# A change to a kernel

A Trainium2 kernel in raw Bass. Each change is traced through the code before it is run; then its result is given, and at the end why.

## The inputs

From the reference program:

~~~python
kernel_name = 'mk_dlrm_tower_d1_rec_r8_151c11'
~~~

The reference program's inputs, by name, type and shape:

~~~text
r_dense_t: float32 [512, 256]
ids: int32 [512, 26]
tbl_0: float32 [12500, 64]
tbl_1: float32 [1000, 64]
tbl_2: float32 [12500, 64]
tbl_3: float32 [1000, 64]
tbl_4: float32 [1000, 64]
tbl_5: float32 [125000, 64]
tbl_6: float32 [125000, 64]
tbl_7: float32 [12500, 64]
tbl_8: float32 [125000, 64]
tbl_9: float32 [12500, 64]
tbl_10: float32 [1000, 64]
tbl_11: float32 [1250, 64]
tbl_12: float32 [1000, 64]
tbl_13: float32 [12500, 64]
tbl_14: float32 [1250, 64]
tbl_15: float32 [1000, 64]
tbl_16: float32 [12500, 64]
tbl_17: float32 [1000, 64]
tbl_18: float32 [1250, 64]
tbl_19: float32 [1000, 64]
tbl_20: float32 [1000, 64]
tbl_21: float32 [1000, 64]
tbl_22: float32 [1000, 64]
tbl_23: float32 [12500, 64]
tbl_24: float32 [12500, 64]
tbl_25: float32 [1000, 64]
W_top1: float32 [768, 512]
b_top1: float32 [512]
W_top2: float32 [512, 256]
b_top2: float32 [256]
W_top3: float32 [256, 1]
L0_rec_Wd: float32 [128, 256]
L0_rec_gd: float32 [128]
L0_rec_bd: float32 [128]
L0_rec_Ws: float32 [128, 64]
L0_rec_gs: float32 [128]
L0_rec_bs: float32 [128]
L0_rec_Wsi: float32 [32, 26]
L0_rec_gsi: float32 [32]
L0_rec_bsi: float32 [32]
L0_rec_Wl: float32 [512, 528]
L0_rec_gl: float32 [512]
L0_rec_bl: float32 [512]
~~~

## The kernel

This version passes the check below. Parts that the changes do not touch are left out, as marked.

~~~python
from contextlib import ExitStack
import numpy as np
import concourse.bass as bass
from concourse import mybir
VOCAB = [12500, 1000, 12500, 1000, 1000, 125000, 125000, 12500, 125000, 12500, 1000, 1250, 1000,
         12500, 1250, 1000, 12500, 1000, 1250, 1000, 1000, 1000, 1000, 12500, 12500, 1000]
B, NF, D, E, PJ = 512, len(VOCAB), 64, 128, 32
DENSE, UO, USED, H1, H2 = 256, 512, 384, 512, 256
P = 128
NBLK = B // P
HALF = P // 2
NPAIR = HALF * NF // P
US = 512 // PJ
UNITS = HALF // US
NU = NBLK * UNITS
NCOL = PJ + 2
QG = PJ // 4
# ... lines 18 to 21 left out
COLS = [("bq", QG), ("gq", QG), ("bp", 1), ("gp", 1), ("bs", 1), ("gd", 1), ("bd", 1),
        ("gl", USED // P), ("bl", USED // P), ("b1", H1 // P), ("b2", H2 // P), ("w3", H2 // P)]
# ... lines 24 to 29 left out
def build(nc, tables, index, consts, small, ws_t, gs_row, wsi_rows, dense_t, wd_t, wl, wlx, w1, w2, out):
    F32, I32 = mybir.dt.float32, mybir.dt.int32
    ALU, ACT, AX = mybir.AluOpType, mybir.ActivationFunctionType, mybir.AxisListType
    with ExitStack() as ctx:
        def sb(name, shape, dt=F32):
            return ctx.enter_context(nc.sbuf_tensor(name, shape, dt))
        def sem(name):
            return ctx.enter_context(nc.semaphore(name))
        def bank(name):
            return ctx.enter_context(nc.psum_tensor(name, [P, 512], F32))
        zscr = nc.dram_tensor("zscr", (2, UNITS, P, ZF), F32, kind="Internal").ap()
        idx_in = sb("idx_in", [P, 2, NBLK * NPAIR * 2], I32)
        idx = sb("idx", [P, NBLK * NPAIR * 2], I32)
# ... lines 43 to 45 left out
        gs_sb = sb("gs_sb", [P, E])
# ... lines 47 to 49 left out
        wl_sb = sb("wl_sb", [P, QG, UO])
        wlx_sb = sb("wlx_sb", [PJ, UO])
        w1_sb = sb("w1_sb", [P, (USED + DENSE) // P, H1])
        w2_sb = sb("w2_sb", [P, H1 // P, H2])
        ident = const[:, 0:P]
        mask = const[:, P:P + NPAIR * SPAN].rearrange("p (c k) -> p c k", k=SPAN)
        eye = const[:, P + NPAIR * SPAN:P + NPAIR * SPAN + PJ]
        col = {}
        n = 0
        for name, width in COLS:
            col[name] = cols[:, n:n + width]
            n += width
        eps = sb("eps", [P, 1])
        ones = sb("ones", [P, P])
        wsm = sb("wsm", [P, 2])
        wsc = sb("wsc", [P, E])
        wscg = sb("wscg", [P, E])
        wsce = sb("wsce", [P, P])
        gbd = sb("gbd", [P, P])
        wsim = sb("wsim", [P, 2, NPAIR])
        wsic = sb("wsic", [P, NPAIR, PJ])
        wexp = sb("wexp", [P, NPAIR, SPAN, PJ])
        bias = sb("bias", [P, PJ])
        gg = sb("gg", [P, QG])
        wg = sb("wg", [P, QG, UO])
# ... lines 75 to 84 stand in the diff
        xstat = sb("xstat", [P, NBLK, 6])
        xmv = sb("xmv", [P, NBLK, 2])
        xsd = sb("xsd", [P, NBLK])
        xrs = sb("xrs", [P, NBLK])
        xn = sb("xn", [P, NBLK, E])
        xT = sb("xT", [P, B])
        xsum = sb("xsum", [P, B])
        rows = sb("rows", [P, NBLK * NPAIR, 2 * D])
# ... lines 93 to 95 left out
        esd = sb("esd", [P, 8])
# ... lines 97 to 99 left out
        t1 = sb("t1", [P, 2, 2, US, PJ])
        t2 = sb("t2", [P, 2, US, PJ])
        tss = sb("tss", [P, 2, US])
        tsd = sb("tsd", [P, 2, US])
        trs = sb("trs", [P, 2, US])
        T = sb("T", [P, 2, 2, HALF, NCOL])
# ... lines 106 to 113 stand in the diff
        znT = sb("znT", [P, USED // P, P])
        h1 = sb("h1", [P, H1 // P, P])
        h2 = sb("h2", [P, H2 // P, P])
        ysb = sb("ysb", [1, B])
        pA = [bank("pA0"), bank("pA1")]
# ... lines 119 to 124 stand in the diff
        ld_wl = [sem(f"ld_wl{i}") for i in range(QG // 2)]
        idx_ready, fills_ready, wsc_ready, wsic_ready, wexp_ready = map(
            sem, ["idx_ready", "fills_ready", "wsc_ready", "wsic_ready", "wexp_ready"])
# ... lines 128 to 135 stand in the diff
            sem, ["r_done", "r_sb", "g_done", "e_mul", "e_sum", "e_var", "e_std", "e_rs", "s_sb"])
        v_done, v_sb, y_done, t1_sb, t_sq, t_var, t_std, t_rs, t_sb, xcol_sb, xrow_sb = map(
# ... lines 138 to 151 stand in the diff
            return NPAIR * k + pairs[0], len(pairs)
        def block_at(step, lag):
            k, m = divmod(step - lag, UNITS)
            return k if m == 0 and 0 <= k < LAST else None
        def tile_T(n):
            k, m = divmod(n, UNITS)
            return T[:, k % 2, :, US * m:US * (m + 1), :]
        @block.sync
        def _(sp):
            for dst, src, done in [(idx_in[:], index, ld_index), (ws_sb[:], ws_t, ld_ws), (const[:], consts, ld_const),
                                   (wsi_sb[:], wsi_rows, ld_wsi), (gs_sb[:], gs_row, ld_gs), (cols[:], small, ld_cols),
                                   (wd_sb[:], wd_t, ld_wd), (dense_sb[:], dense_t, ld_dense), (wlx_sb[:], wlx, ld_wlx)]:
                sp.dma_start(dst, src).then_inc(done, 16)
            for q in range(0, QG, 2):
                sp.dma_start(wl_sb[:, q:q + 2, :], wl[:, q:q + 2, :]).then_inc(ld_wl[q // 2], 16)
            sp.wait_ge(r_done, 1)
            for c in range((USED + DENSE) // P):
                first = P * c if P * c < USED else P * c + UO - USED
                sp.dma_start(w1_sb[:, c, :], w1[first:first + P, :]).then_inc(ld_w1, 16)
            sp.wait_ge(r_done, 2)
            sp.dma_start(w2_sb[:], w2.rearrange("(c p) n -> p c n", p=P)).then_inc(ld_w2, 16)
            for n in range(NU - 1):
                k, m = divmod(n, UNITS)
# ... lines 175 to 178 left out
                if m == UNITS - 1 or n == NU - 2:
# ... lines 180 to 182 left out
                    if k:
                        sp.wait_ge(u_done, k)
                    src = zscr[k % 2].rearrange("m (s p) f -> p (m s) f", p=PJ)[:, 0:4 * units]
                    for r in range(4):
                        sp.dma_start(zr[PJ * r:PJ * (r + 1), 0:4 * units],
                                     src[:, :, QG * G8 * r:QG * G8 * (r + 1)]).then_inc(zr_sb, 16)
                    for r in range(2):
                        sp.dma_start(z9[PJ * r:PJ * (r + 1), 0:4 * units],
                                     src[:, :, G8 * (PJ + r):G8 * (PJ + r + 1)]).then_inc(zr_sb, 16)
            sp.wait_ge(o_sb, NBLK)
            sp.dma_start(out, ysb[:]).then_inc(out_done, 16)
            sp.wait_ge(out_done, 16)
        @block.gpsimd
        def _(pool):
            pool.wait_ge(idx_ready, 1)
            for n in range(NU):
                first, count = unit_rows(n)
                for j in range(first, first + count):
                    for h in range(2):
                        pool.indirect_dma_start(
                            out=rows[:, j, h * D:(h + 1) * D], out_offset=None, in_=tables,
                            in_offset=bass.IndirectOffsetOnAxis(ap=idx[:, 2 * j + h:2 * j + h + 1], axis=0),
                        ).then_inc(gathered[n], 16)
        @block.tensor
        def _(pe):
            mm = nc.tensor.matmul
            NK = (USED + DENSE) // P
            def transposes(n):
                first, count = unit_rows(n)
                if n >= 2:
                    pe.wait_ge(e_mul, n - 1)
                pe.wait_ge(gathered[n], 32 * count)
                for j in range(count):
                    got = nc.tensor.transpose(pA[n % 2][:, P * j:P * (j + 1)], rows[:, first + j, :], ident)
                got.then_inc(r_done, 1)
            def gram(n):
                _, count = unit_rows(n)
                pe.wait_ge(r_sb, n + 1)
                for j in range(count):
                    got = mm(pA[n % 2][:, P * j:P * (j + 1)], rowsT[:, n % 2, j, :], gbd[:], start=True, stop=True)
                got.then_inc(g_done, 1)
            def mix(n):
                m = n % UNITS
                pairs = unit_pairs(m)
                pe.wait_ge(s_sb, n + 1)
                if n:
                    pe.wait_ge(v_sb, n)
                for i, j in enumerate(pairs):
                    lo, hi = chunk_samples(j)
                    for u in range(lo // US, hi // US + 1):
                        a, z = max(lo, US * u), min(hi, US * (u + 1) - 1)
                        first = j == (US * NF * u) // P
                        for h in range(2):
                            got = mm(pV[(n - m + u) % 2][D * h:D * (h + 1), PJ * (a - US * u):PJ * (z + 1 - US * u)],
                                     srow[:, n % 2, i, D * h:D * (h + 1)], wexp[:, j, a - lo:z + 1 - lo, :],
                                     start=first, stop=j == last_pair(u), skip_group_check=True)
                got.then_inc(v_done, 1)
            def embed(n):
                pe.wait_ge(v_sb, n + 1)
                for h in range(2):
                    if n:
                        pe.wait_ge(t1_sb, 2 * (n - 1) + h + 1)
                    mm(pT[h][:], wscg[D * h:D * (h + 1), :], vsb[D * h:D * (h + 1), n % 2, :],
                       start=True, stop=True).then_inc(y_done, 1)
            def interact(n):
                k = n // UNITS
                t = tile_T(n)
                pe.wait_ge(t_sb, 2 * (n + 1))
                pe.wait_ge(xcol_sb, k + 1)
                if n:
                    pe.wait_ge(zs_sb, n)
                for g in range(G8):
                    for s in range(4):
                        h, i = s // 2, 2 * g + s % 2
                        got = mm(pZ[PJ * s:PJ * (s + 1), NCOL * g:NCOL * (g + 1)], t[:, h, i, 0:PJ], t[:, h, i, :],
                                 start=True, stop=True)
# ... lines 259 to 265 stand in the diff
                    if k == 0:
                        pe.wait_ge(w_ready, QG)
                        pe.wait_ge(w9_ready, 1)
                    if k == LAST:
                        pe.wait_ge(zc_dve, 1)
# ... lines 271 to 312 stand in the diff
                    got = mm(pU[32:64, :], beye[:, q, :], wl_sb[:, q, :], start=q == 0, stop=q == QG - 1)
                if part[-1] == QG - 1:
                    got.then_inc(wb_done, 1)
            def single_rows():
                pe.wait_ge(ld_wlx, 16)
                pe.wait_ge(wb_sb, 1)
                mm(pU[64:65, :], col["bp"][0:32, :], wlx_sb[:], start=True, stop=True)
                mm(pU[96:97, :], bp64[32:64, :], wbraw[32:64, :], start=True, stop=True).then_inc(wrow_done, 1)
            def hidden_bias():
                pe.wait_ge(ld_w1, 16 * NK)
                pe.wait_ge(w9_ready, 1)
                for m in range(H1 // P):
                    for c in range(USED // P):
# ... lines 326 to 331 stand in the diff
            pe.wait_ge(wsic_ready, 1)
            pe.wait_ge(fills_ready, 1)
            mm(pZ[:, 0:PJ], ones[0:NF, :], wsic[0:NF, 0, :], start=True, stop=True).then_inc(bias_done, 1)
            pe.wait_ge(wt_sb, 1)
            mm(pA[1][:, 0:D], wsce[:], wsce[:, 0:D], start=True, stop=True).then_inc(gm_done, 1)
            pe.wait_ge(ld_dense, 16)
            pe.wait_ge(ld_wd, 16)
            for b in range(NBLK):
                for c in range(DENSE // P):
# ... lines 341 to 363 stand in the diff
                    s_rows(range(4, QG))
                if n == 3:
                    single_rows()
                if n == 4:
                    hidden_bias()
                if (k := block_at(n, U0)) is not None:
                    upper(k, range(0, 4))
# ... lines 371 to 391 stand in the diff
        def _(act):
            a = nc.scalar
            def turned_rows(n):
                _, count = unit_rows(n)
                if n >= 2:
                    act.wait_ge(g_done, n - 1)
                act.wait_ge(r_done, n + 1)
                a.copy(rowsT[:, n % 2, 0:count, :],
                       pA[n % 2][:, 0:P * count].rearrange("p (j r) -> p j r", r=P)).then_inc(r_sb, 1)
            def row_deviation(n):
                _, count = unit_rows(n)
                act.wait_ge(e_var, n + 1)
                a.activation(esd[:, 0:2 * count], evar[:, 1, 0:2 * count], ACT.Sqrt, bias=eps[:], scale=1.0).then_inc(e_std, 1)
            def mixed(n):
                if n >= 2:
                    act.wait_ge(y_done, 2 * (n - 1))
                act.wait_ge(v_done, n + 1)
                a.copy(vsb[:, n % 2, :], pV[n % 2][:]).then_inc(v_sb, 1)
            def squares(n):
                for h in range(2):
                    act.wait_ge(t1_sb, 2 * n + h + 1)
                    a.activation(t2[:, h], t1[:, n % 2, h], ACT.Square).then_inc(t_sq, 1)
            def deviations(n):
                for h in range(2):
                    act.wait_ge(t_var, 2 * n + h + 1)
                    a.activation(tsd[:, h], tss[:, h], ACT.Sqrt, bias=eps[:], scale=1.0 / PJ).then_inc(t_std, 1)
            def interactions(n):
                act.wait_ge(z_done, n + 1)
                if n >= 2:
                    act.wait_ge(zw[n % 2], 16 * (n // 2))
                got = pZ[:, 0:ZF].rearrange("p (g q) -> p g q", q=NCOL)
                a.copy(zs[:, n % 2, 0:PJ * G8].rearrange("p (r g i) -> p g r i", g=G8, i=QG),
                       got[:, :, 0:PJ].rearrange("p g (r i) -> p g r i", i=QG))
                a.copy(zs[:, n % 2, PJ * G8:].rearrange("p (q g) -> p g q", g=G8), got[:, :, PJ:]).then_inc(zs_sb, 1)
            def x_columns(k):
                if k >= 2:
                    act.wait_ge(z_done, UNITS * (k - 1))
                for h in range(2):
                    src = xT[:, P * k:P * (k + 1)].rearrange("e (m h b g) -> e h m g b", m=UNITS, h=2, b=2)[:, h]
                    got = a.copy(T[:, k % 2, h, :, PJ].rearrange("e (m g b) -> e m g b", m=UNITS, b=2), src)
                got.then_inc(xcol_sb, 1)
            def x_row(k):
# ... lines 434 to 471 stand in the diff
                    for s in range(4):
# ... lines 473 to 528 stand in the diff
            answered(LAST)
        @block.vector
        def _(dve):
            v = nc.vector
            n_setup = [0]
            def then(ins):
                n_setup[0] += 1
                ins.then_inc(setup, 1)
                dve.wait_ge(setup, n_setup[0])
            def row_variance(n):
                first, count = unit_rows(n)
                dve.wait_ge(g_done, n + 1)
                v.tensor_tensor(prod[:, 0:count, :], pA[n % 2][:, 0:P * count].rearrange("p (j r) -> p j r", r=P),
                                rows[:, first:first + count, :], ALU.mult).then_inc(e_mul, 1)
                dve.wait_ge(e_mul, n + 1)
                v.tensor_reduce(out=evar[:, 0, 0:2 * count], in_=prod[:, 0:count, :].rearrange("p j (h d) -> p (j h) d", d=D),
                                op=ALU.add, axis=AX.X).then_inc(e_sum, 1)
                dve.wait_ge(e_sum, n + 1)
                v.tensor_scalar(evar[:, 1, 0:2 * count], evar[:, 0, 0:2 * count], 0.0, None, ALU.max).then_inc(e_var, 1)
            def scaled_rows(n):
                first, count = unit_rows(n)
                dve.wait_ge(e_std, n + 1)
                v.reciprocal(ers[:, 0:2 * count], esd[:, 0:2 * count]).then_inc(e_rs, 1)
                dve.wait_ge(e_rs, n + 1)
                if n >= 2:
                    dve.wait_ge(v_done, n - 1)
                v.tensor_tensor(srow[:, n % 2, 0:count, :].rearrange("p j (h d) -> p (j h) d", d=D),
                                rows[:, first:first + count, :].rearrange("p j (h d) -> p (j h) d", d=D),
                                ers[:, 0:2 * count].unsqueeze(2).to_broadcast([P, 2 * count, D]), ALU.mult).then_inc(s_sb, 1)
            def biased(n):
                if n >= 2:
                    dve.wait_ge(t_sb, 2 * (n - 1))
                for h in range(2):
                    dve.wait_ge(y_done, 2 * n + h + 1)
                    v.tensor_tensor(t1[:, n % 2, h], pT[h][:].rearrange("p (a b) -> p a b", b=PJ),
                                    bias[:].unsqueeze(1).to_broadcast([P, US, PJ]), ALU.add).then_inc(t1_sb, 1)
            def variances(n):
                for h in range(2):
                    dve.wait_ge(t_sq, 2 * n + h + 1)
                    v.tensor_reduce(out=tss[:, h], in_=t2[:, h], op=ALU.add, axis=AX.X).then_inc(t_var, 1)
            def normalised(n):
                if n >= 2 * UNITS:
                    dve.wait_ge(z_done, n - 2 * UNITS + 1)
                for h in range(2):
                    dve.wait_ge(t_std, 2 * n + h + 1)
                    v.reciprocal(trs[:, h], tsd[:, h]).then_inc(t_rs, 1)
# ... lines 575 to 583 stand in the diff
                dve.wait_ge(u_done, k)
                for r in range(r1):
                    for s in range(4):
                        v.tensor_copy(zr[PJ * r:PJ * (r + 1), 4 * m + s, :],
                                      zs[PJ * s:PJ * (s + 1), n % 2, QG * G8 * r:QG * G8 * (r + 1)])
                for r in range(2):
                    for s in range(4):
                        got = v.tensor_copy(z9[PJ * r:PJ * (r + 1), 4 * m + s, :],
                                            zs[PJ * s:PJ * (s + 1), n % 2, G8 * (PJ + r):G8 * (PJ + r + 1)])
                got.then_inc(zc_dve, 1)
            def columns():
                dve.wait_ge(ld_cols, 16)
                dve.wait_ge(bias_done, 1)
                v.tensor_scalar(bias[:], pZ[:, 0:PJ], col["bs"], None, ALU.mult).then_inc(bias_sb, 1)
# ... lines 598 to 611 stand in the diff
                v.tensor_scalar(w9[32:64, :], pU[32:64, :], col["gp"][32:64, :], None, ALU.mult)
                dve.wait_ge(ld_wlx, 16)
                v.tensor_scalar(w9[0:32, :], wlx_sb[:], col["gp"][0:32, :], None, ALU.mult)
# ... lines 615 to 624 stand in the diff
                    got = v.tensor_scalar(w1g[:, c, :], w1_sb[:, c, :], col["gl"][:, c:c + 1], None, ALU.mult)
                got.then_inc(w1_ready, 1)
            def hidden_bias():
                dve.wait_ge(b1_done, 1)
                v.tensor_tensor(b1p[:], pU[:, 0:H1 // P], col["b1"], ALU.add).then_inc(b1_ready, 1)
            v.memset(eps[:], EPS)
            v.memset(ones[:], 1.0).then_inc(fills_ready, 1)
            dve.wait_ge(ld_index, 16)
            v.tensor_tensor(idx[:], idx_in[:, 0, :], idx_in[:, 1, :], ALU.add).then_inc(idx_ready, 1)
            dve.wait_ge(ld_ws, 16)
            then(v.tensor_reduce(out=wsm[:, 0:1], in_=ws_sb[:], op=ALU.add, axis=AX.X))
            then(v.tensor_scalar(wsm[:, 1:2], wsm[:, 0:1], 1.0 / E, None, ALU.mult))
            n_setup[0] += 1
            v.tensor_scalar(wsc[:], ws_sb[:], wsm[:, 1:2], None, ALU.subtract).then_inc(setup, 1)
            dve.wait_ge(setup, n_setup[0])
            v.memset(gbd[:], 0.0).then_inc(wsc_ready, 1)
            dve.wait_ge(ld_wsi, 16)
            then(v.tensor_reduce(out=wsim[:, 0, :], in_=wsi_sb[:], op=ALU.add, axis=AX.X))
# ... lines 643 to 655 stand in the diff
                got = v.tensor_tensor(wexp[:, c], wsic[:, c, :].unsqueeze(1).to_broadcast([P, SPAN, PJ]),
                                      mask[:, c, :].unsqueeze(2).to_broadcast([P, SPAN, PJ]), ALU.mult)
            got.then_inc(wexp_ready, 1)
            dve.wait_ge(x_done, 1)
            for b in range(NBLK):
                got = v.bn_stats(xstat[:, b, :], pU[:, E * b:E * (b + 1)])
            then(got)
# ... lines 663 to 685 stand in the diff
                if n == 3:
                    single_rows()
# ... lines 688 to 702 stand in the diff
    first_row = np.concatenate([[0], np.cumsum(VOCAB)[:-1]]).astype(np.int32)
    r = np.arange(P * NPAIR)
    t, n = r // NF, r % NF
    half = np.arange(2)[:, None]
    sample = 2 * US * (t // US) + G8 * (2 * half + t % 2) + t % US // 2
    ids = a["ids"].reshape(NBLK, P, NF)[:, sample, n[None, :]].reshape(NBLK, 2, NPAIR, P)
    ids = ids.transpose(3, 0, 2, 1).reshape(P, NBLK * NPAIR * 2)
    offs = np.broadcast_to(first_row[n].reshape(NPAIR, P).T[:, None, :, None],
                           (P, NBLK, NPAIR, 2)).reshape(P, NBLK * NPAIR * 2)
    index = np.stack([ids, offs], axis=1).astype(np.int32)
# ... lines 713 to 717 left out
    consts = np.concatenate([np.eye(P, dtype=np.float32), mask.reshape(P, -1), eye], axis=1)
    gsi, bsi = a["L0_rec_gsi"], a["L0_rec_bsi"]
    parts = {
        "bq": np.repeat(bsi.reshape(4, QG), PJ, axis=0), "gq": np.repeat(gsi.reshape(4, QG), PJ, axis=0),
        "bp": np.tile(bsi, 4)[:, None], "gp": np.tile(gsi, 4)[:, None],
        "bs": a["L0_rec_bs"][:, None],
        "gd": a["L0_rec_gd"][:, None], "bd": a["L0_rec_bd"][:, None],
        "gl": a["L0_rec_gl"][:USED].reshape(-1, P).T, "bl": a["L0_rec_bl"][:USED].reshape(-1, P).T,
        "b1": a["b_top1"].reshape(-1, P).T, "b2": a["b_top2"].reshape(-1, P).T,
        "w3": a["W_top3"].reshape(-1, P).T,
    }
    small = np.concatenate([parts[name] for name, _ in COLS], axis=1)
    ws_t = np.tile(a["L0_rec_Ws"].T, (2, 1))
    gs_row = np.broadcast_to(a["L0_rec_gs"][None, :], (P, E))
    wsi_rows = a["L0_rec_Wsi"].T[n].reshape(NPAIR, P, PJ).transpose(1, 0, 2)
    dense_t = a["r_dense_t"].T.reshape(DENSE // P, P, B).transpose(1, 0, 2)
    wd_t = a["L0_rec_Wd"].T.reshape(DENSE // P, P, E).transpose(1, 0, 2)
# ... lines 735 to 738 left out
    wl_t = np.concatenate([a["L0_rec_Wl"].T, np.zeros((1, UO), np.float32)], axis=0)
    wl = wl_t[pair.reshape(PJ, 4, QG).transpose(1, 0, 2)].reshape(P, QG, UO)
# ... lines 741 to 756 left out
~~~

## The check

Each version is built for the chip and then run in the instruction-level simulator with its race detector on. The run must end, and the outputs must be finite and agree with the reference within bounds. A version can fail by a data race, a semaphore race, a deadlock, NaN or inf, wrong values, a read of memory that it has not written, or a refusal by the build. The simulator fills memory that was never written with NaN and refuses most reads of bytes that still belong to an earlier tile. The race detector takes semaphore waits and drains, with what follows from them, as order. Queue order serves between TensorE's matmuls and transposes, except in the row-tile case below; on another engine it does not order a compute instruction's write after an earlier compute instruction's read, whatever the distance. It also counts as data races, when nothing orders them, two engines on one PSUM bank and 32-partition quadrant, reads included; two matmuls from different row tiles of one tiling mode into one bank and quadrant; and two Pool instructions in which different Q7 cores both read or both write the same 16 partitions, the cores being counted from each operand's start partition. A wait on an engine's compute instruction covers its earlier compute instructions. Most reads of SBUF or PSUM bytes last written under another tensor's name are refused, padding included.

## Change 1, to the kernel above

~~~diff
--- before.py
+++ after.py
@@ -75,10 +75,6 @@
         beye = sb("beye", [P, QG, PJ])
         bp64 = sb("bp64", [P, 1])
         w9 = sb("w9", [P, UO])
-        w9c = sb("w9c", [P, UO])
-        wlm = sb("wlm", [P, 2, QG])
-        wljunk = sb("wljunk", [P, 2, UO])
-        w9m = sb("w9m", [P, 2])
         wbraw = sb("wbraw", [P, UO])
         w1g = sb("w1g", [P, USED // P, H1])
         b1p = sb("b1p", [P, H1 // P])
@@ -106,8 +102,8 @@
         zs = sb("zs", [P, 2, ZF])
         zr = sb("zr", [P, 4 * UNITS, G8 * QG])
         z9 = sb("z9", [P, 4 * UNITS, G8])
-        ujunk = sb("ujunk", [P, UO])
-        uss = sb("uss", [P, 1])
+        ustat = sb("ustat", [P, 6])
+        umv = sb("umv", [P, 2])
         usd = sb("usd", [P, 1])
         urs = sb("urs", [P, 1])
         un = sb("un", [P, USED])
@@ -119,6 +115,14 @@
         pV = [bank("pV0"), bank("pV1")]
         pT = [bank("pT0"), bank("pT1")]
         pZ, pU = bank("pZ"), bank("pU")
+        def upper_bank(k):
+            return pA[0] if k == NBLK - 1 else pU
+        def turn_bank(k):
+            return pA[1] if k == NBLK - 1 else pU
+        def hidden_bank(k):
+            return pV[0] if k == NBLK - 1 else pU
+        def answer_bank(k):
+            return pV[1] if k == NBLK - 1 else pU
         ld_index, ld_const, ld_cols, ld_ws, ld_gs, ld_wsi = map(
             sem, ["ld_index", "ld_const", "ld_cols", "ld_ws", "ld_gs", "ld_wsi"])
         ld_dense, ld_wd, ld_wlx, ld_w1, ld_w2 = map(sem, ["ld_dense", "ld_wd", "ld_wlx", "ld_w1", "ld_w2"])
@@ -128,8 +132,8 @@
         wt_done, wt_sb, gm_done, gbd_ready = map(sem, ["wt_done", "wt_sb", "gm_done", "gbd_ready"])
         x_done, x_var, x_std, x_norm = map(sem, ["x_done", "x_var", "x_std", "x_norm"])
         xT_done, xT_sb, xsum_done, xsum_sb = map(sem, ["xT_done", "xT_sb", "xsum_done", "xsum_sb"])
-        bias_done, bias_sb, beye_ready, wb_done, wb_sb, wrow_done, w9_ready, w_ready = map(
-            sem, ["bias_done", "bias_sb", "beye_ready", "wb_done", "wb_sb", "wrow_done", "w9_ready", "w_ready"])
+        bias_done, bias_sb, beye_ready, wb_done, wb_sb, wrow_done, w9_ready, w_ready, gg_ready = map(
+            sem, ["bias_done", "bias_sb", "beye_ready", "wb_done", "wb_sb", "wrow_done", "w9_ready", "w_ready", "gg_ready"])
         w1_ready, b1_done, b1_ready = map(sem, ["w1_ready", "b1_done", "b1_ready"])
         gathered = [sem(f"gathered{i}") for i in range(NU)]
         r_done, r_sb, g_done, e_mul, e_sum, e_var, e_std, e_rs, s_sb = map(
@@ -138,14 +142,13 @@
             sem, ["v_done", "v_sb", "y_done", "t1_sb", "t_sq", "t_var", "t_std", "t_rs", "t_sb", "xcol_sb", "xrow_sb"])
         z_done, zs_sb, zr_sb, zc_dve, zc_act = map(sem, ["z_done", "zs_sb", "zr_sb", "zc_dve", "zc_act"])
         zw = [sem("zw0"), sem("zw1")]
-        u_done, u_sq, u_std, u_rs, u_sb = map(sem, ["u_done", "u_sq", "u_std", "u_rs", "u_sb"])
+        u_done, u_var, u_std, u_sb = map(sem, ["u_done", "u_var", "u_std", "u_sb"])
         zT_done, zT_sb, h1_done, h1_sb, h2_done, h2_sb, o_done, o_sb, out_done = map(
             sem, ["zT_done", "zT_sb", "h1_done", "h1_sb", "h2_done", "h2_sb", "o_done", "o_sb", "out_done"])
-        wlm_sum = sem("wlm_sum")
         setup = sem("setup")
         block = ctx.enter_context(nc.Block())
         LAST = NBLK - 1
-        U0, U1, MLP, TOP = UNITS + 2, UNITS + 3, UNITS + 4, UNITS + 5
+        U0, U1, MLP, TOP = UNITS + 3, UNITS + 4, UNITS + 5, UNITS + 6
         def unit_rows(n):
             k, m = divmod(n, UNITS)
             pairs = unit_pairs(m)
@@ -259,7 +262,7 @@
                 got.then_inc(z_done, 1)
             def upper(k, part):
                 if part[0] == 0:
-                    if k:
+                    if k and k != LAST:
                         pe.wait_ge(o_sb, k)
                     pe.wait_ge(zr_sb, 16 * 6 * (k + 1))
                     pe.wait_ge(xrow_sb, k + 1)
@@ -271,42 +274,54 @@
                         pe.wait_ge(zc_act, 1)
                 for q in part:
                     if q < QG:
-                        mm(pU[:], zr[:].rearrange("p a (g i) -> p (a g) i", i=QG)[:, :, q], wg[:, q, :], start=q == 0, stop=False)
+                        mm(upper_bank(k)[:], zr[:].rearrange("p a (g i) -> p (a g) i", i=QG)[:, :, q], wg[:, q, :], start=q == 0, stop=False)
                     else:
-                        mm(pU[:], z9[:].rearrange("p a g -> p (a g)"), w9c[:], start=False, stop=True).then_inc(u_done, 1)
+                        mm(upper_bank(k)[:], z9[:].rearrange("p a g -> p (a g)"), w9[:], start=False, stop=True).then_inc(u_done, 1)
             def turn(k):
                 pe.wait_ge(u_sb, k + 1)
                 for c in range(USED // P):
-                    got = nc.tensor.transpose(pU[:, P * c:P * (c + 1)], un[:, P * c:P * (c + 1)], ident)
+                    got = nc.tensor.transpose(turn_bank(k)[:, P * c:P * (c + 1)], un[:, P * c:P * (c + 1)], ident)
                 got.then_inc(zT_done, 1)
-            def hidden1(k):
-                pe.wait_ge(zT_sb, k + 1)
+            def hidden1(k, part):
+                if k != LAST or part[0] == 0:
+                    pe.wait_ge(zT_sb, k + 1)
                 if k == 0:
                     pe.wait_ge(w1_ready, 1)
-                for m in range(H1 // P):
-                    for c in range(NK):
+                for c in part:
+                    for m in range(H1 // P):
                         lhs = (w1g[:, c, P * m:P * (m + 1)] if c < USED // P else w1_sb[:, c, P * m:P * (m + 1)])
                         rhs = znT[:, c, :] if c < USED // P else dense_sb[:, c - USED // P, P * k:P * (k + 1)]
-                        got = mm(pU[:, P * m:P * (m + 1)], lhs, rhs, start=c == 0, stop=c == NK - 1)
-                got.then_inc(h1_done, 1)
+                        got = mm(hidden_bank(k)[:, P * m:P * (m + 1)], lhs, rhs, start=c == USED // P and m == 0,
+                                 stop=c == USED // P - 1, skip_group_check=True)
+                if part[-1] == USED // P - 1:
+                    got.then_inc(h1_done, 1)
             def hidden2(k):
                 pe.wait_ge(h1_sb, k + 1)
                 if k == 0:
                     pe.wait_ge(ld_w2, 16)
                 for m in range(H2 // P):
                     for c in range(H1 // P):
-                        got = mm(pU[:, P * m:P * (m + 1)], w2_sb[:, c, P * m:P * (m + 1)], h1[:, c, :],
+                        got = mm(turn_bank(k)[:, P * m:P * (m + 1)], w2_sb[:, c, P * m:P * (m + 1)], h1[:, c, :],
                                  start=c == 0, stop=c == H1 // P - 1)
                 got.then_inc(h2_done, 1)
             def answer(k):
                 pe.wait_ge(h2_sb, k + 1)
                 for c in range(H2 // P):
-                    got = mm(pU[0:1, 0:P], col["w3"][:, c:c + 1], h2[:, c, :], start=c == 0, stop=c == H2 // P - 1)
+                    got = mm(answer_bank(k)[0:1, 0:P], col["w3"][:, c:c + 1], h2[:, c, :], start=c == 0, stop=c == H2 // P - 1)
                 got.then_inc(o_done, 1)
+            def x_turned():
+                pe.wait_ge(x_norm, 1)
+                pe.wait_ge(bias_sb, 1)
+                for b in range(NBLK):
+                    got = nc.tensor.transpose(pZ[:, P * b:P * (b + 1)], xn[:, b, :], ident)
+                got.then_inc(xT_done, 1)
+            def x_sums():
+                pe.wait_ge(xT_sb, 1)
+                mm(pU[64:65, :], ones[:, 0:1], xT[:], start=True, stop=True).then_inc(xsum_done, 1)
             def s_rows(part):
                 if part[0] == 0:
                     pe.wait_ge(beye_ready, 1)
-                    pe.wait_ge(x_norm, 1)
+                    pe.wait_ge(xsum_sb, 1)
                 for q in part:
                     if q % 2 == 0:
                         pe.wait_ge(ld_wl[q // 2], 16)
@@ -326,6 +341,7 @@
                         got = mm(pU[:, m:m + 1], w1_sb[:, c, P * m:P * (m + 1)], col["bl"][:, c:c + 1],
                                  start=c == 0, stop=c == USED // P - 1)
                 got.then_inc(b1_done, 1)
+            DENSE_PART, UPPER_PART = range(USED // P, NK), range(USED // P)
             pe.wait_ge(ld_const, 16)
             pe.wait_ge(wsc_ready, 1)
             nc.tensor.transpose(pA[0][:, 0:P], wsc[:], ident).then_inc(wt_done, 1)
@@ -341,23 +357,30 @@
                     got = mm(pU[:, E * b:E * (b + 1)], dense_sb[:, c, P * b:P * (b + 1)], wd_sb[:, c, :],
                              start=c == 0, stop=c == DENSE // P - 1)
             got.then_inc(x_done, 1)
-            pe.wait_ge(x_norm, 1)
-            for b in range(NBLK):
-                got = nc.tensor.transpose(pT[0][:, P * b:P * (b + 1)], xn[:, b, :], ident)
-            got.then_inc(xT_done, 1)
-            pe.wait_ge(xT_sb, 1)
-            mm(pT[1][64:65, :], ones[:, 0:1], xT[:], start=True, stop=True).then_inc(xsum_done, 1)
             pe.wait_ge(gbd_ready, 1)
-            pe.wait_ge(wexp_ready, 1)
-            pe.wait_ge(xsum_sb, 1)
-            pe.wait_ge(bias_sb, 1)
-            for n in range(NU):
-                transposes(n)
+            for n in range(NU + 2):
+                if n < NU:
+                    transposes(n)
+                if 0 < n <= NU:
+                    if n == 1:
+                        pe.wait_ge(wexp_ready, 1)
+                    mix(n - 1)
                 if (k := block_at(n, MLP)) is not None:
                     turn(k)
                 if (k := block_at(n, TOP)) is not None:
                     hidden2(k)
-                gram(n)
+                if n < NU:
+                    gram(n)
+                if n == 0:
+                    x_turned()
+                if n == NU + 1:
+                    interact(n - 2)
+                if 0 < n <= NU:
+                    embed(n - 1)
+                if n == 0:
+                    x_sums()
+                if 2 <= n <= NU:
+                    interact(n - 2)
                 if n == 1:
                     s_rows(range(0, 4))
                 if n == 2:
@@ -371,21 +394,16 @@
                 if (k := block_at(n, U1)) is not None:
                     upper(k, range(4, QG + 1))
                 if (k := block_at(n, MLP)) is not None:
-                    hidden1(k)
+                    hidden1(k, DENSE_PART)
+                    hidden1(k, UPPER_PART)
                 if (k := block_at(n, TOP)) is not None:
                     answer(k)
-                mix(n)
-                embed(n)
-                if n:
-                    interact(n - 1)
-            turn(LAST - 1)
-            hidden1(LAST - 1)
-            interact(NU - 1)
+            upper(LAST, range(0, QG + 1))
             hidden2(LAST - 1)
             answer(LAST - 1)
-            upper(LAST, range(0, QG + 1))
+            hidden1(LAST, DENSE_PART)
             turn(LAST)
-            hidden1(LAST)
+            hidden1(LAST, UPPER_PART)
             hidden2(LAST)
             answer(LAST)
         @block.scalar
@@ -434,38 +452,33 @@
                 if k:
                     act.wait_ge(u_done, k)
                 a.copy(z9[64:65].rearrange("p a g -> p (a g)"), xsum[64:65, P * k:P * (k + 1)]).then_inc(xrow_sb, 1)
-            def upper_norm(k):
-                act.wait_ge(u_done, k + 1)
-                a.activation(ujunk[:], pU[:], ACT.Square, accum_out=uss[:]).then_inc(u_sq, 1)
-                act.wait_ge(u_sq, k + 1)
-                a.activation(usd[:], uss[:], ACT.Sqrt, bias=eps[:], scale=1.0 / UO).then_inc(u_std, 1)
-            def upper_scaled(k):
-                act.wait_ge(u_rs, k + 1)
-                a.activation(un[:], pU[:, 0:USED], ACT.Copy, scale=urs[:]).then_inc(u_sb, 1)
+            def upper_deviation(k):
+                act.wait_ge(u_var, k + 1)
+                a.activation(usd[:], umv[:, 1:2], ACT.Sqrt, bias=eps[:], scale=1.0).then_inc(u_std, 1)
             def upper_turned(k):
                 act.wait_ge(zT_done, k + 1)
-                a.copy(znT[:], pU[:, 0:USED].rearrange("p (c n) -> p c n", n=P)).then_inc(zT_sb, 1)
+                if k:
+                    act.wait_ge(h1_done, k)
+                a.copy(znT[:], turn_bank(k)[:, 0:USED].rearrange("p (c n) -> p c n", n=P)).then_inc(zT_sb, 1)
             def relu1(k):
                 act.wait_ge(h1_done, k + 1)
                 if k == 0:
                     act.wait_ge(b1_ready, 1)
                 for m in range(H1 // P):
-                    got = a.activation(h1[:, m, :], pU[:, P * m:P * (m + 1)], ACT.Relu, bias=b1p[:, m:m + 1])
+                    got = a.activation(h1[:, m, :], hidden_bank(k)[:, P * m:P * (m + 1)], ACT.Relu, bias=b1p[:, m:m + 1])
                 got.then_inc(h1_sb, 1)
             def relu2(k):
                 act.wait_ge(h2_done, k + 1)
                 for m in range(H2 // P):
-                    got = a.activation(h2[:, m, :], pU[:, P * m:P * (m + 1)], ACT.Relu, bias=col["b2"][:, m:m + 1])
+                    got = a.activation(h2[:, m, :], turn_bank(k)[:, P * m:P * (m + 1)], ACT.Relu, bias=col["b2"][:, m:m + 1])
                 got.then_inc(h2_sb, 1)
             def answered(k):
                 act.wait_ge(o_done, k + 1)
-                a.copy(ysb[0:1, P * k:P * (k + 1)], pU[0:1, 0:P]).then_inc(o_sb, 1)
-            def wl_sums(part):
+                a.copy(ysb[0:1, P * k:P * (k + 1)], answer_bank(k)[0:1, 0:P]).then_inc(o_sb, 1)
+            def scaled_weights(part):
                 for q in part:
                     act.wait_ge(ld_wl[q // 2], 16)
-                    if q >= 2:
-                        act.wait_ge(wlm_sum, q - 1)
-                    a.activation(wljunk[:, q % 2, :], wl_sb[:, q, :], ACT.Copy, accum_out=wlm[:, 0, q:q + 1]).then_inc(wlm_sum, 1)
+                    a.activation(wg[:, q, :], wl_sb[:, q, :], ACT.Copy, scale=gg[:, q:q + 1]).then_inc(w_ready, 1)
             def relaid(n, r0):
                 k, m = divmod(n, UNITS)
                 for r in range(r0, 4):
@@ -473,56 +486,57 @@
                         got = a.copy(zr[PJ * r:PJ * (r + 1), 4 * m + s, :],
                                      zs[PJ * s:PJ * (s + 1), n % 2, QG * G8 * r:QG * G8 * (r + 1)])
                 got.then_inc(zc_act, 1)
+            act.wait_ge(fills_ready, 1)
+            a.activation(esd[:, 0:1], eps[:], ACT.Sqrt)
             act.wait_ge(wt_done, 1)
             a.copy(wsce[:], pA[0][:, 0:P]).then_inc(wt_sb, 1)
-            act.wait_ge(fills_ready, 1)
             act.wait_ge(x_var, 1)
             a.activation(xsd[:], xmv[:, :, 1], ACT.Sqrt, bias=eps[:], scale=1.0).then_inc(x_std, 1)
             act.wait_ge(ld_cols, 16)
-            act.wait_ge(xT_done, 1)
-            a.activation(xT[:], pT[0][:], ACT.Identity, bias=col["bd"], scale=col["gd"]).then_inc(xT_sb, 1)
-            act.wait_ge(xsum_done, 1)
-            a.copy(xsum[64:65, :], pT[1][64:65, :]).then_inc(xsum_sb, 1)
-            act.wait_ge(xT_sb, 1)
-            act.wait_ge(xsum_sb, 1)
-            for n in range(NU):
-                turned_rows(n)
-                if n % UNITS == 1:
+            for n in range(NU + 2):
+                if n < NU:
+                    turned_rows(n)
+                if n == 0:
+                    act.wait_ge(xT_done, 1)
+                    a.activation(xT[:], pZ[:], ACT.Identity, bias=col["bd"], scale=col["gd"]).then_inc(xT_sb, 1)
+                    act.wait_ge(xT_sb, 1)
+                if n == UNITS * (n // UNITS) + 1 and n < NU:
                     x_columns(n // UNITS)
-                if (k := block_at(n, U0)) is not None:
-                    x_row(k)
+                if 0 < n <= NU:
+                    mixed(n - 1)
+                if n < NU:
+                    row_deviation(n)
+                if n == 0:
+                    act.wait_ge(xsum_done, 1)
+                    a.copy(xsum[64:65, :], pU[64:65, :]).then_inc(xsum_sb, 1)
+                    act.wait_ge(xsum_sb, 1)
+                    act.wait_ge(gg_ready, 1)
                 if (k := block_at(n, MLP)) is not None:
                     upper_turned(k)
                 if (k := block_at(n, TOP)) is not None:
                     relu2(k)
-                row_deviation(n)
-                if n:
+                if (k := block_at(n, U0)) is not None:
+                    x_row(k)
+                if 0 < n <= NU:
+                    squares(n - 1)
+                if n >= 2:
+                    interactions(n - 2)
+                if n < 4:
+                    scaled_weights(range(2 * n, 2 * n + 2))
+                if 0 < n <= NU:
                     deviations(n - 1)
-                mixed(n)
+                if (k := block_at(n, U1)) is not None:
+                    upper_deviation(k)
                 if (k := block_at(n, MLP)) is not None:
                     relu1(k)
                 if (k := block_at(n, TOP)) is not None:
                     answered(k)
-                if (k := block_at(n, U1)) is not None:
-                    upper_norm(k)
-                squares(n)
-                if n:
-                    interactions(n - 1)
-                if (k := block_at(n, U1)) is not None:
-                    upper_scaled(k)
-                if 1 <= n <= 4:
-                    wl_sums(range(2 * n - 2, 2 * n))
-            upper_turned(LAST - 1)
-            deviations(NU - 1)
-            relu1(LAST - 1)
-            x_row(LAST)
-            interactions(NU - 1)
             act.wait_ge(zs_sb, NU)
             relaid(NU - 1, 3)
+            x_row(LAST)
             relu2(LAST - 1)
             answered(LAST - 1)
-            upper_norm(LAST)
-            upper_scaled(LAST)
+            upper_deviation(LAST)
             upper_turned(LAST)
             relu1(LAST)
             relu2(LAST)
@@ -575,9 +589,16 @@
                     dve.wait_ge(t_rs, 2 * n + h + 1)
                     v.tensor_tensor(tile_T(n)[:, h, :, 0:PJ], t1[:, n % 2, h],
                                     trs[:, h].unsqueeze(2).to_broadcast([P, US, PJ]), ALU.mult).then_inc(t_sb, 1)
-            def upper_inverse(k):
+            def upper_moments(k):
+                dve.wait_ge(u_done, k + 1)
+                then(v.bn_stats(ustat[:], upper_bank(k)[:]))
+                v.bn_aggr(umv[:], ustat[:]).then_inc(u_var, 1)
+            def upper_scaled(k):
                 dve.wait_ge(u_std, k + 1)
-                v.reciprocal(urs[:], usd[:]).then_inc(u_rs, 1)
+                then(v.reciprocal(urs[:], usd[:]))
+                if k:
+                    dve.wait_ge(zT_done, k)
+                v.tensor_scalar(un[:], upper_bank(k)[:, 0:USED], umv[:, 0:1], urs[:], ALU.subtract, ALU.mult).then_inc(u_sb, 1)
             def relaid(n, r1):
                 k, m = divmod(n, UNITS)
                 dve.wait_ge(zs_sb, n + 1)
@@ -598,14 +619,8 @@
                 for q in range(QG):
                     got = v.tensor_scalar(beye[:, q, :], eye, col["bq"][:, q:q + 1], None, ALU.mult)
                 got.then_inc(beye_ready, 1)
-                v.tensor_scalar(gg[:], col["gq"], col["gp"], 0.5, ALU.mult, ALU.mult)
+                v.tensor_scalar(gg[:], col["gq"], col["gp"], 0.5, ALU.mult, ALU.mult).then_inc(gg_ready, 1)
                 v.tensor_scalar(bp64[:], col["bp"], float(E) / 2, None, ALU.mult)
-            def wl_rows(part):
-                for q in part:
-                    dve.wait_ge(wlm_sum, q + 1)
-                    then(v.tensor_scalar(wlm[:, 1, q:q + 1], wlm[:, 0, q:q + 1], 1.0 / UO, None, ALU.mult))
-                    v.tensor_scalar(wg[:, q, :], wl_sb[:, q, :], wlm[:, 1, q:q + 1], gg[:, q:q + 1],
-                                    ALU.subtract, ALU.mult).then_inc(w_ready, 1)
             def s_rows():
                 dve.wait_ge(wb_done, 1)
                 v.tensor_copy(wbraw[32:64, :], pU[32:64, :]).then_inc(wb_sb, 1)
@@ -615,10 +630,7 @@
             def single_rows():
                 dve.wait_ge(wrow_done, 1)
                 v.tensor_copy(w9[64:65, :], pU[64:65, :])
-                then(v.tensor_copy(w9[96:97, :], pU[96:97, :]))
-                then(v.tensor_reduce(out=w9m[:, 0:1], in_=w9[:], op=ALU.add, axis=AX.X))
-                then(v.tensor_scalar(w9m[:, 1:2], w9m[:, 0:1], 1.0 / UO, None, ALU.mult))
-                v.tensor_scalar(w9c[:], w9[:], w9m[:, 1:2], None, ALU.subtract).then_inc(w9_ready, 1)
+                v.tensor_copy(w9[96:97, :], pU[96:97, :]).then_inc(w9_ready, 1)
             def hidden_weights():
                 dve.wait_ge(ld_w1, 16 * ((USED + DENSE) // P))
                 for c in range(USED // P):
@@ -643,13 +655,16 @@
             then(v.tensor_scalar(wsim[:, 1, :], wsim[:, 0, :], 1.0 / PJ, None, ALU.mult))
             v.tensor_tensor(wsic[:], wsi_sb[:], wsim[:, 1, :].unsqueeze(2).to_broadcast([P, NPAIR, PJ]),
                             ALU.subtract).then_inc(wsic_ready, 1)
-            dve.wait_ge(ld_gs, 16)
-            v.tensor_tensor(wscg[:], wsc[:], gs_sb[:], ALU.mult)
+            v.memset(T[:, :, :, :, PJ + 1].rearrange("p k h i -> p (k h) i"), 1.0)
+            v.memset(w9[:], 0.0)
+            then(v.memset(z9[:], 0.0))
+            v.memset(z9[96:97], 1.0)
             dve.wait_ge(gm_done, 1)
             for h in range(2):
                 got = v.tensor_scalar(gbd[D * h:D * (h + 1), D * h:D * (h + 1)], pA[1][D * h:D * (h + 1), 0:D],
                                       1.0 / E, None, ALU.mult)
             got.then_inc(gbd_ready, 1)
+            columns()
             dve.wait_ge(wsic_ready, 1)
             dve.wait_ge(ld_const, 16)
             for c in range(NPAIR):
@@ -663,23 +678,23 @@
             for b in range(NBLK):
                 got = v.bn_aggr(xmv[:, b, :], xstat[:, b, :])
             got.then_inc(x_var, 1)
+            dve.wait_ge(ld_gs, 16)
+            v.tensor_tensor(wscg[:], wsc[:], gs_sb[:], ALU.mult)
             dve.wait_ge(x_std, 1)
             then(v.reciprocal(xrs[:], xsd[:]))
             for b in range(NBLK):
                 got = v.tensor_scalar(xn[:, b, :], pU[:, E * b:E * (b + 1)], xmv[:, b, 0:1], xrs[:, b:b + 1],
                                       ALU.subtract, ALU.mult)
             got.then_inc(x_norm, 1)
-            columns()
-            v.memset(T[:, :, :, :, PJ + 1].rearrange("p k h i -> p (k h) i"), 1.0)
-            v.memset(w9[:], 0.0)
-            then(v.memset(z9[:], 0.0))
-            v.memset(z9[96:97], 1.0)
-            for n in range(NU):
-                row_variance(n)
+            for n in range(NU + 1):
+                if n < NU:
+                    row_variance(n)
+                if n:
+                    biased(n - 1)
+                if n < NU:
+                    scaled_rows(n)
                 if n:
                     variances(n - 1)
-                scaled_rows(n)
-                if n:
                     normalised(n - 1)
                 if n == 2:
                     s_rows()
@@ -688,15 +703,12 @@
                 if n == 4:
                     hidden_weights()
                     hidden_bias()
-                biased(n)
                 if (k := block_at(n, U1)) is not None:
-                    upper_inverse(k)
-                if 1 <= n <= 4:
-                    wl_rows(range(2 * n - 2, 2 * n))
-            variances(NU - 1)
-            normalised(NU - 1)
+                    upper_moments(k)
+                    upper_scaled(k)
             relaid(NU - 1, 3)
-            upper_inverse(LAST)
+            upper_moments(LAST)
+            upper_scaled(LAST)
 def layout(inputs):
     a = {k: np.asarray(v) for k, v in inputs.items()}
     tables = np.concatenate([a[f"tbl_{f}"] for f in range(NF)], axis=0)
~~~

### Trace

**Step 1. The diff by hunk.**
- Buffers: `w9c`, `wlm`, `wljunk`, `w9m`, `ujunk`, `uss` go; `ustat` [P,6] and `umv` [P,2] come.
- Bank helpers: block 3 (LAST) uses pA[0], pA[1], pV[0], pV[1]; the others keep pU.
- Semaphores: `gg_ready`, `u_var` come; `u_sq`, `u_rs`, `wlm_sum` go. Lags become U0..TOP = 7, 8, 9, 10.
- PE: `upper` uses raw `w9`; `hidden1` is split over c; `x_turned` (pZ) and `x_sums` (pU) move into trip 0; the loop has 18 trips with mix/embed one late and interact two late.
- ACT: weights are scaled by `gg` only; LN squares go; the loop is re-skewed; `relaid` precedes `x_row(LAST)`.
- DVE: `bn_stats`/`bn_aggr` and the final scaling; `columns()`, memsets and `wscg` move; 17 trips.

**Step 2. Arithmetic of the norm.** Does dropping the centred weights change values? Earlier, `wg` and `w9c` had their mean over 512 columns removed, so u had zero row mean. Now `bn_stats(ustat[:], upper_bank(k)[:])` covers all 512 columns, and `un` is (u − mean)·rs on 0:384. Centring after the linear sum gives the same number, and the Sqrt uses the variance with scale 1.0. Rows 65–95 and 97–127 of `w9` stay zero from `v.memset(w9[:], 0.0)`. The operand is one PSUM tensor with SBUF pointer scalars, which is legal.

**Step 3. Accumulation in `hidden1`.** DENSE_PART = 3, 4 and UPPER_PART = 0, 1, 2. Only c=3, m=0 has `start`. On trn2 that flag clears the written-bits of the whole 2 KiB bank over the quadrants written, as the Trainium skill's PSUM page states; M=128 covers all four. The c=3 writes of m=1..3 then overwrite and everything later adds. No other matmul enters that bank before c=2: for LAST, `turn` uses pA[1] while pV[0] is open. `h1_done` is raised at c=2. The sum is whole.

**Step 4. Block trips.** k=0: n=7, 8, 9, 10; k=1: 11..14; k=2: 15, 16, 17 and TOP at 18. PE and ACT run n=0..17, so `hidden2(LAST - 1)`, `answer(LAST - 1)`, `relu2(LAST - 1)` and `answered(LAST - 1)` after the loops complete k=2. DVE reaches n=16, which includes U1 for k=2. Each block stage occurs once.

**Step 5. Prologue on PSUM and inputs.** `columns()` now precedes DVE's `ld_const` wait, yet reads `eye`. Is it ordered? DVE has passed `gm_done`, and PE waited `ld_const` before that; the read is covered. `x_turned` overwrites pZ after `bias_sb`; ACT reads pZ after `xT_done`; `interact(0)` writes pZ at n=2, after PE waited `xT_sb` in `x_sums`. `x_sums` writes pU[64:65] after `x_norm`, when DVE has finished reading pU. `s_rows` waits `xsum_sb`. pA[1]'s gm product is read before `gbd_ready`, and pA[0] before `wt_sb`, both waited before the transposes.

ACT's early write of `esd[:, 0:1]` reads eps after `fills_ready`. The later `esd` write is ordered by wt_sb → gm_done → x_var. `bias` is read by DVE in `biased(0)` after `y_done`, which follows PE's `bias_sb` wait. `wscg` precedes `x_norm` on DVE, which PE waited.

**Step 6. `gg` and the scaled weights.** ACT waits `gg_ready` in trip 0 before `scaled_weights`. Trips 0..3 produce q = 0..7, eight increments, and `upper(0)` waits `w_ready` 8. `w9_ready` is raised by the last copy and covers the first.

**Step 7. Single buffers under the new skew.** On DVE, `v.reciprocal(trs[:, h]...)` of unit n rewrites what the multiply of unit n−1 reads. Queue order does not cover that. `embed(n)` on PE precedes `interact(n-1)`, so `y_done` does not help. But `t_std` 2n+1 comes from `deviations(n)` in ACT trip n+1, after `interactions(n-1)`, which waited `z_done` n, and that interact waited `t_sb` 2n. Covered, h=0 included.

`ers`: `scaled_rows(n)` waits `e_std` n+1; ACT's `mixed(n-1)` stands before `row_deviation(n)` and its `v_done` n came from a mix that waited `s_sb` n. Covered.

`t2`: `squares(n)` waits `t1_sb` of `biased(n)`, which follows `variances(n-1)` on DVE. `vsb`, `srow`, `t1`, pT and pV keep counted waits that fit the new order.

**Step 8. Progress.** Trip 8: PE mix(7) needs s_sb 8 (DVE 7); gram(8) needs ACT turned_rows(8); embed(7) needs mixed(7); interact(6) needs t_sb 14 (DVE 7). The final part of `upper(0)` then raises `u_done` 1. ACT 8 ends on `u_var` 1; DVE 8 reaches `upper_moments(0)` after `normalised(7)`, whose `deviations(7)` comes earlier in ACT 8. Trip 9: turn(0) needs u_sb 1, already possible; `upper_turned(0)` sits after `row_deviation(9)`, whose gram(9) follows turn on PE. No cycle.

Trip 0: ACT waits `xT_done` after `turned_rows(0)`; PE issues gram(0), then `x_turned`, then `x_sums` waits `xT_sb`. Trip 17: turn(2) uses u_sb 3 from DVE 16, then interact(15) uses t_sb 32, then `hidden1(2)`. SP blocks for `u_done` 1 after unit 7, and PE trip 8 needs none of its later stores. Nothing closes a loop.

**Step 9. pU before and between blocks.** `hidden_bias` on DVE reads pU at DVE n=4; `upper(0)` at PE n=7 follows interact(4), waiting `t_sb` 10 from DVE n=5. Ordered. `upper(1)` and `upper(2)` wait `o_sb`. For k=3 that wait is skipped, but the bank is pA[0].

**Step 10. LAST's banks and buffers.** pA[0]: last read by row_variance(14), covered by `zc_dve`. pA[1]: `turn(LAST)` waits `u_sb` 4 from DVE, after row_variance(15). pV[0]: the dense part has no `zT_sb` wait, but embed(15) waited `v_sb` 16, after all `mixed` reads. pV[1] is covered likewise. `hidden2(LAST)` rewrites pA[1] after `h1_sb`, which follows `upper_turned`.

ACT's `relaid` now precedes `x_row(LAST)` and its `u_done` 3 wait; does `zr` race with `upper(2)`? At n=16 ACT waited `u_var` 3, which DVE raised after `u_done` 3. Covered. `znT` is guarded by `h1_done` k, `un` by `zT_done` k. `umv`, `urs` and `ustat` are rewritten only after `u_done` k+1, which follows `turn(k-1)` and its `u_sb` wait.

**Step 11. Weighing.** No changed line leaves a fault. Lines 175–182 (SP stores) and some waits are left out but unchanged. The riskiest access is the rewrite of `trs`, closed by `act.wait_ge(z_done, n + 1)` ahead of `deviations`; next is the unguarded dense start into pV[0], closed by `pe.wait_ge(v_sb, n + 1)`. The forecast is that the version passes.

Verdict before the run: it passes the check (chance of passing: 88 in 100).

### Result

The version passed the check.

## Why change 1 passed

A near version failed with a data race:

~~~text
PsumBankConflict: PSUM bank conflict (core 0): Activation READ(pU) and the earlier PE WRITE(pU) both use PSUM bank 7, partitions 0-31, and nothing orders them: the earlier instruction is PE instruction #472 and engine Activation is only synchronized with PE instructions through #430.
Prior Instruction I-1052 :  PE Matmult out=[dt.float32@pU_set+384:[[512, 128], [1, 128]]] in=[dt.float32@dense_sb_set+512:[[1024, 128], [1, 128]], dt.float32@w1_sb_set+2432:[[2560, 128], [1, 128]]] start_tensor_calc=False stop_tensor_calc=False tile_size=(128, 128) tile_position=(0, 0) 
[cut]
~~~

From that version to this one:

~~~diff
--- before.py
+++ after.py
@@ -284,7 +284,7 @@
                 got.then_inc(zT_done, 1)
             def hidden1(k, part):
-                if part[0] != USED // P:
+                if k != LAST or part[0] == 0:
                     pe.wait_ge(zT_sb, k + 1)
-                elif k == 0:
+                if k == 0:
                     pe.wait_ge(w1_ready, 1)
                 for c in part:
~~~

The easiest place to break is the split first layer. For blocks before LAST, `turn_bank(k)` and `hidden_bank(k)` are both pU: PE transposes into pU, ACT copies it out in `upper_turned(k)`, and the dense matmuls then overwrite it. They need no `znT`, so the wait looks unnecessary for their operands, yet it protects the bank. The passing code keeps it: `if k != LAST or part[0] == 0:` before `pe.wait_ge(zT_sb, k + 1)`. For LAST the dense part may skip it, since the transposes use pA[1] and the dense sums pV[0].

The near version had `if part[0] != USED // P:`, which skipped the wait for the dense part of every block. The message's PE write agrees. `dense_sb_set+512` is c=4 of block 0, `w1_sb_set+2432` is 4·512+384, and `pU_set+384` is m=3, so this is the last dense matmul of block 0. The ACT read is likely the copy in `upper_turned(0)`, ordered after PE only through #430, not #472.

The deciding rule is the checker's and the PSUM page's: two engines on one bank and quadrant need an order.

On a chip. No chip run of this version is shown, and a pass in the simulator leaves that open.

The trace in hindsight. The forecast was right. Steps 7 and 10 decided most of it: their counts hold, for example `t_sb` 2n before `trs` is rewritten, and `v_sb` 16 before the dense start into pV[0]. The gap is the case k < LAST. Step 3 checked only the written-bits of the shared bank, and step 10 only LAST's missing wait; neither tested ACT's copy of the transposes out of pU against the dense matmuls of blocks 0 to 2, the place where the near version failed. The result settles the doubt about LAST's skipped wait and the re-skewed waits, for the simulator only. Step 11 noted that the left-out SP store lines were not seen.

To carry over. When part of a matmul group is moved ahead of the data it does not need, check whether the wait it drops also kept its output bank free of another engine's read, separately for each block whose bank choice differs.
